# A change to a kernel

A Trainium2 kernel in raw Bass. Each change is traced through the code before it is run; then its result is given, and at the end why.

## The inputs

The reference program's inputs, by name, type and shape:

~~~text
x: float32 [8, 256, 128]
ctx_1024: float32 [8, 512, 128]
mask_Bx1xS2_ik0: int32 [8, 1, 512]
g_xattn: float32 [1]
g_ffn: float32 [1]
L0_xattn_Wq: float32 [128, 128]
L0_xattn_bq: float32 [128]
L0_xattn_Wk: float32 [128, 128]
L0_xattn_bk: float32 [128]
L0_xattn_Wv: float32 [128, 128]
L0_xattn_bv: float32 [128]
L0_xattn_Wo: float32 [128, 128]
L0_xattn_bo: float32 [128]
L0_ffn_router_w: float32 [128, 8]
L0_ffn_gate_proj: float32 [8, 128, 352]
L0_ffn_up_proj: float32 [8, 128, 352]
L0_ffn_down_proj: float32 [8, 352, 128]
~~~

## The kernel

This version passes the check below. Parts that the changes do not touch are left out, as marked.

~~~python
from contextlib import ExitStack
import concourse.bass as bass
from concourse import mybir
F32 = mybir.dt.float32
F32R = mybir.dt.float32r
BF16 = mybir.dt.bfloat16
I32 = mybir.dt.int32
U32 = mybir.dt.uint32
ALU = mybir.AluOpType
ACT = mybir.ActivationFunctionType
AX = mybir.AxisListType
P = 128
D = 128
B, SQ, SK = 8, 256, 512
H, DH = 16, 8
G = 4
BL = H // G
GR = P // G
QT = SQ // P
KT = SK // P
NTOK = B * SQ
TT = NTOK // P
# ... lines 23 to 27 left out
SCALE = float(DH) ** -0.5
EPS = 1e-5
NE, TOPK, F = 8, 2, 352
FC = -(-F // P)
FP = FC * P
REC = D + 1
CAP = NTOK + P
BLANK = NE * CAP
NOWHERE = 2 * TOPK * NTOK
BIG = 3.0e38
def wait(eng, sem, value):
    if isinstance(value, int) and value <= 0:
        return
    eng.wait_ge(sem, value)
def build(nc, x, ctxT, mask, wq, bq, wk, bk, wv, bv, wo, bo, g, wr, wgate, wup, wdown, out):
    ctx = ExitStack()
    with ctx:
        def sb(name, shape, dt=F32):
            return ctx.enter_context(nc.sbuf_tensor(name, shape, dt))
# ... lines 47 to 50 left out
        def sems(prefix, names):
            return {k: sem(prefix + k) for k in names.split()}
        lists = nc.dram_tensor("lists", (BLANK + P, REC), F32).ap()
        places = nc.dram_tensor("places", (TOPK * NTOK, D), F32).ap()
        x_sb = sb("x_sb", [P, TT, D])
        xn = sb("xn", [P, TT, D])
        xnT = sb("xnT", [P, NTOK])
        ident = sb("ident", [P, P])
        before = sb("before", [P, P], BF16)
# ... lines 60 to 70 left out
        tg = sb("tg", [P, 2])
# ... lines 72 to 74 left out
        lows = sb("lows", [P, 2])
        split_q = sb("split_q", [P, 1])
        split_k = sb("split_k", [P, 1])
        sel = sb("sel", [P, H, P], F32R)
        selw = sb("selw", [P, H])
# ... lines 80 to 82 left out
        rstd = sb("rstd", [P, TT])
        varp = sb("varp", [P, TT])
        mask_in = sb("mask_in", [P, B, KT], I32)
        keep = sb("keep", [P, B, KT])
        early = sb("early", [P, 1])
        early_row = sb("early_row", [1, P])
        early_n = sb("early_n", [1, 1], I32)
        iota_e = sb("iota_e", [P, NE])
# ... lines 91 to 96 stand in the diff
        cnt = sb("cnt", [P, NE])
        gap = sb("gap", [P, TT])
        arena_r = att("arena_r", [P, 15360], F32R)
        arena = att("arena", [P, 3400])
        mrows = att("mrows", [P, KT, P])
        q_t = att("q_t", [P, BL, SQ])
        q_hi = att("q_hi", [P, BL, SQ], F32R)
        k_new = att("k_new", [P, BL, P], F32R)
        k_t = att("k_t", [P, BL, P])
        k_hi = att("k_hi", [P, BL, P], F32R)
        mraw = att("mraw", [P, KT, QT, H])
        mall = att("mall", [P, QT, H])
        mhi = att("mhi", [P, QT, H], F32R)
        mm = att("mm", [P, QT, P])
        mT = att("mT", [P, SQ], F32R)
        pt = att("pt", [P, 2, G * SQ])
        den = att("den", [P, SQ])
        ot0 = att("ot0", [P, SQ])
        oT = att("oT", [P, SQ])
        stats2 = att("stats2", [P, QT, 6])
        mv2 = att("mv2", [P, QT, 2])
        var2 = att("var2", [P, QT])
        rstd2 = att("rstd2", [P, QT])
        hrec = att("hrec", [P, 2, QT, TOPK, REC])
        hT = att("hT", [P, SQ])
        logit = att("logit", [P, QT, NE])
        top = att("top", [P, QT, NE])
        topi = att("topi", [P, QT, NE], U32)
        topf = att("topf", [P, QT, TOPK])
        hot = att("hot", [P, QT, TOPK, NE])
        selb = att("selb", [P, QT, NE], BF16)
        pos = att("pos", [P, QT, NE])
        prod = att("prod", [P, QT, TOPK, NE])
        rowf = att("rowf", [P, QT, TOPK])
        rowi = att("rowi", [P, 2, QT, TOPK], U32)
        s_ps = pb("s_ps", [P, 4, 512])
        pv_ps = pb("pv_ps", [P, 512])
        k_ps = pb("k_ps", [P, 512])
        q_ps = pb("q_ps", [P, 512])
        m_ps = pb("m_ps", [P, 512])
# ... lines 137 to 143 stand in the diff
                sp.dma_start(mask_in[:, :, :], mask.rearrange("p (b t) -> p b t", b=B)).then_inc(S["mask"], 16)
                sp.dma_start(x_sb[:, :, :], x.rearrange("(t p) d -> p t d", p=P)).then_inc(S["x"], 16)
                sp.dma_start(wq_sb[:, :, :], wq).then_inc(S["w"], 16)
                sp.dma_start(wk_sb[:, :, :], wk).then_inc(S["w"], 16)
                sp.dma_start(wv_sb[:, :], wv).then_inc(S["w"], 16)
                sp.dma_start(wo_sb[:, :], wo).then_inc(S["w"], 16)
                sp.dma_start(bq_sb[:, :], bq).then_inc(S["w"], 16)
                sp.dma_start(bk_sb[:, :], bk).then_inc(S["w"], 16)
# ... lines 152 to 155 left out
                sp.wait_ge(S["wdz"], 1)
                for a, w in enumerate((wgate, wup)):
                    sp.dma_start(w_lo[:, :, a * F:(a + 1) * F].bitcast(F32),
                                 w.rearrange("e p f -> p e f")).then_inc(S["gu"], 16)
# ... lines 160 to 164 left out
            def _(pool):
# ... lines 166 to 170 left out
                pool.memset(blank[:, D:REC], float(NOWHERE)).then_inc(S["blank"], 1)
                pool.wait_ge(S["ident"], 1)
                pool.affine_select(out=ident[:, :], in_=ident[:, :], compare_op=ALU.not_equal, fill=1.0, base=0,
                                   pattern=[[-1, P]], channel_multiplier=1).then_inc(S["ident_d"], 1)
                pool.wait_ge(S["ones"], 2)
                pool.affine_select(out=before[:, :], in_=before[:, :], compare_op=ALU.is_ge, fill=0.0, base=-1,
                                   pattern=[[1, P]], channel_multiplier=-1).then_inc(S["tri"], 1)
                pool.iota(iota_e[:, :], pattern=[[1, NE]], base=0, channel_multiplier=0,
                          allow_small_or_imprecise_dtypes=True).then_inc(S["base"], 1)
                pool.iota(base_e[:, :], pattern=[[CAP, NE]], base=0, channel_multiplier=0,
                          allow_small_or_imprecise_dtypes=True).then_inc(S["base"], 1)
                pool.iota(cnt[:, :], pattern=[[CAP, NE]], base=0, channel_multiplier=0,
# ... lines 183 to 188 stand in the diff
                pool.tensor_tensor(rstd[:, :], varp[:, :], halves[:, :], ALU.pow).then_inc(S["rs"], 1)
                pool.memset(arena_r[:, 3 * BD // 4:BD].bitcast(F32), 0.0).then_inc(S["zero"], 1)
                pool.memset(mrows[:, :, :], 0.0).then_inc(S["zero"], 1)
                pool.wait_ge(S["blank"], 2)
                pool.dma_start(lists[BLANK:BLANK + P, :], blank[:, :]).then_inc(S["wr"], 16)
                pool.wait_ge(S["wr"], 16)
            @block.scalar
            def _(act):
                act.wait_ge(S["g"], 32)
                act.activation(tg[:, :], tg_in[:, :], ACT.Tanh).then_inc(S["tg"], 1)
                for c in range(NTOK // 512):
                    act.wait_ge(S["xT_ps"], c + 1)
                    act.activation(xnT[:, c * 512:(c + 1) * 512], s_ps[:, c, :], ACT.Copy).then_inc(S["xT"], 1)
            @block.vector
            def _(dve):
                dve.memset(wd_sb[F - (FC - 1) * P:P, :, FC - 1, :], 0.0).then_inc(S["wdz"], 1)
                dve.memset(mm[:, :, :], 0.0)
                dve.memset(arena[:, :], 0.0).then_inc(S["zero"], 1)
                dve.wait_ge(S["mask"], 16)
                dve.tensor_scalar(keep[:, :, :], mask_in[:, :, :], 0.0, None, ALU.not_equal).then_inc(S["keep"], 1)
                dve.wait_ge(S["keep"], 1)
                dve.tensor_reduce(early[:, :], keep[:, :, 0:KT - 1], AX.XY, ALU.max).then_inc(S["early"], 1)
# ... lines 211 to 217 left out
                dve.tensor_scalar(varp[:, :], mv[:, :, 1], EPS, None, ALU.add).then_inc(S["var"], 1)
                dve.wait_ge(S["ident_d"], 1)
                iv = ident[:, :].rearrange("p (g r) -> p g r", g=G)
                dve.tensor_reduce(lows[:, 0:1], iv[:, :, 2 * DH:3 * DH], AX.XY, ALU.add).then_inc(S["lows"], 1)
                dve.tensor_reduce(lows[:, 1:2], iv[:, :, DH:2 * DH], AX.XY, ALU.add).then_inc(S["lows"], 1)
                dve.tensor_tensor(selw[:, :], ident[:, 0:H], ident[:, H:2 * H], ALU.add).then_inc(S["selw"], 1)
                dve.wait_ge(S["lows"], 2)
                dve.tensor_scalar(split_q[:, :], lows[:, 0:1], -1.0, None, ALU.mult).then_inc(S["split"], 1)
                dve.tensor_scalar(split_k[:, :], lows[:, 1:2], -1.0, None, ALU.mult).then_inc(S["split"], 1)
                dve.wait_ge(S["selw"], 1)
                dve.tensor_copy(sel[:, :, :], selw[:, :].unsqueeze(2).broadcast_to([P, H, P])).then_inc(S["sel"], 1)
                dve.wait_ge(S["early_ps"], 1)
                dve.tensor_reduce(early_n[:, :], m_ps[0:1, 0:P], AX.X, ALU.max).then_inc(S["early_n"], 1)
                dve.wait_ge(S["rs"], 1)
                for t in range(TT):
                    dve.tensor_scalar(xn[:, t, :], x_sb[:, t, :], mv[:, t, 0:1], rstd[:, t:t + 1],
                                      ALU.subtract, ALU.mult).then_inc(S["ln"], 1)
                dve.wait_ge(S["ln"], TT)
                dve.wait_ge(S["tg"], 1)
                dve.scalar_tensor_tensor(out=x_sb[:, :, :], in0=bo_sb[:, :].unsqueeze(1).broadcast_to([P, TT, D]),
                                         scalar=tg[:, 0:1], in1=x_sb[:, :, :], op0=ALU.mult,
                                         op1=ALU.add).then_inc(S["xb"], 1)
            @block.tensor
            def _(pe):
                pe.wait_ge(S["ident_d"], 1)
                pe.wait_ge(S["early"], 1)
                pe.transpose(m_ps[0:1, 0:P], early[:, :], ident[:, :]).then_inc(S["early_ps"], 1)
                for t in range(TT):
                    pe.wait_ge(S["ln"], t + 1)
                    tr = pe.transpose(s_ps[:, t // 4, (t % 4) * P:(t % 4 + 1) * P], xn[:, t, :], ident[:, :])
                    if t % 4 == 3:
                        tr.then_inc(S["xT_ps"], 1)
# ... lines 250 to 252 left out
        T = sems("b_", "q_ps q_ev q_hi q_spl k_ps k_ev k_hi k_spl mrow v_ps v_ev dn s1 mx mall mhi mlo mm "
                 "mT_ps mT s2 ex pv den ot oT y x2 r_st r_mv r_var r_rs r_h r_hd r_dest r_hT_ps r_hT r_lg_ps "
                 "r_lg r_top r_ti r_tf r_hot r_sel r_gap r_rk_ps r_pos r_prod r_row r_cnt r_rowi w_hi w_lo")
        r_sent = [sem(f"b_sent{u}") for u in range(2)]
# ... lines 257 to 260 left out
        def attention(nt, depth):
# ... lines 262 to 273 left out
            qbd = part(arena_r, at, (depth, BL, G, SQ))
            kbd = part(arena_r, at, (2, BL, G, P))
            assert at[0] <= BD
            qd = part(arena_r, at, (depth, BL, SQ))
            kd = part(arena_r, at, (depth, nt, BL, P))
            assert at[0] <= arena_r.shape[1]
            at = [0]
            ctx_in = part(arena, at, (depth, nt * P))
            vn = part(arena, at, (depth, nt, BL * VSTEP))
            dn = part(arena, at, (depth, nt, BL * DSTEP))
            mrow = mrows[:, 0:depth * nt, :].rearrange("p (u n) k -> p u n k", u=depth)
            assert at[0] <= arena.shape[1]
            U = BL * nt
            def drive(eng, general, iteration):
                if depth == 1:
                    general((0, 0, 0))
                    with eng.Fori(1, B) as n:
                        general((n, n, 0))
                    return
                def row(n, i, u, off):
                    if isinstance(n, int) and not 0 <= n + off < B:
# ... lines 295 to 300 left out
                with eng.Fori(1, B // 2 - 1) as i:
                    run(i * 2, i, 0)
                    run(i * 2 + 1, i, 1)
                for n in range(B - 2, B + 1):
# ... lines 305 to 310 left out
            def sync_(sp):
                def load(at):
                    n, i, u = at
                    wait(sp, T["v_ps"], nt * (n - depth + 1))
                    sp.dma_start(ctx_in[:, u, :],
                                 ctxT[bass.ds(n * P, P), (KT - nt) * P:KT * P]).then_inc(ctx_s[u], 16)
# ... lines 317 to 327 left out
                def k_copy(at, kt):
                    n, i, u = at
                    wait(sp, T["s2"], U * (n - depth + 1))
                    settle(sp)
                    sp.dma_start(kd[:, u, kt, :, :].bitcast(F32), k_new[:, :, :].bitcast(F32)).then_inc(k_cp[u], 16)
                def q_groups(at):
# ... lines 334 to 336 left out
                    wait(sp, T["s2"], U * (n - depth + 1))
# ... lines 338 to 343 left out
                    for kt in range(nt):
                        k_groups(at, kt)
                        k_copy(at, kt)
                    q_groups(at)
                def iteration(on):
                    on(2, load)
                    on(2, k_groups, 0)
# ... lines 351 to 356 stand in the diff
                    pool.tensor_tensor(rstd2[:, :], var2[:, :], halves[:, 0:QT], ALU.pow).then_inc(T["r_rs"], 1)
                def send(at):
                    n, i, u = at
                    pool.wait_ge(T["r_rowi"], n + 1)
                    pool.wait_ge(T["r_hd"], n + 1)
                    settle(pool)
                    for t in range(QT):
                        for k in range(TOPK):
                            pool.indirect_dma_start(
                                lists, bass.IndirectOffsetOnAxis(ap=rowi[:, u, t, k:k + 1], axis=0),
                                hrec[:, u, t, k, :], None, bounds_check=BLANK - 1,
                                oob_is_err=False).then_inc(r_sent[u], 16)
                def w_low(at):
                    n = at[0]
                    pool.wait_ge(T["w_hi"], n + 1)
                    pool.tensor_tensor(w_lo[:, bass.ds(n, 1), :], w_lo[:, bass.ds(n, 1), :].bitcast(F32),
# ... lines 373 to 387 stand in the diff
                    act.wait_ge(T["q_ps"], n * 2 + (r + 1))
                    if r == 0:
                        wait(act, T["q_spl"], n)
                    for j in (2 * r, 2 * r + 1):
                        act.activation(q_t[:, j, :], q_ps[:, (j % 2) * SQ:(j % 2 + 1) * SQ], ACT.Identity,
                                       bias=bq_sb[:, j:j + 1]).then_inc(T["q_ev"], 1)
                    if r == 1:
                        act.wait_ge(T["q_ev"], (n + 1) * BL)
                        act.activation(q_hi[:, :, :], q_t[:, :, :], ACT.Copy).then_inc(T["q_hi"], 1)
# ... lines 397 to 425 left out
                def w_high(at):
                    act.wait_ge(S["gu"], 32)
                    act.activation(w_hi[:, bass.ds(at[0], 1), :], w_lo[:, bass.ds(at[0], 1), :].bitcast(F32),
                                   ACT.Copy).then_inc(T["w_hi"], 1)
                def general(at):
                    q_out(at, 0)
                    q_out(at, 1)
                    for kt in range(nt):
                        k_out(at, kt)
                    mT_out(at)
# ... lines 436 to 443 stand in the diff
                    on(0, exps, 0)
                    on(2, q_out, 1)
                    on(0, exps, 1)
                    on(2, k_out, 0)
                    on(0, exps, 2)
                    on(-1, hT_out)
                    on(0, exps, 3)
                    on(1, mT_out)
                    on(0, w_high)
                drive(act, general, iteration)
            def vector_(dve):
                def kept(at):
                    return keep[:, bass.ds(at[0], 1), KT - nt:KT].rearrange("p a t -> p (a t)")
                def mask_rows(at):
                    n, i, u = at
                    wait(dve, T["k_ps"], nt * (n - depth + 1))
                    dve.tensor_scalar(mrow[:, u, :, :].rearrange("p n (g r) -> p n g r", g=G)[:, :, :, MASK_ROW],
                                      kept(at).unsqueeze(2).broadcast_to([P, nt, G]), 1.0, -MASKED, ALU.subtract,
                                      ALU.mult).then_inc(T["mrow"], 1)
                def ones_in(at):
                    n, i, u = at
                    wait(dve, T["pv"], U * (n - depth + 1))
                    settle(dve)
                    dve.tensor_copy(dn[:, u, :, :].rearrange("p n (j c) -> p n j c", j=BL)[:, :, :, 0:DH],
                                    kept(at).unsqueeze(2).unsqueeze(3).broadcast_to([P, nt, BL, DH])
                                    ).then_inc(T["dn"], 1)
                def q_split(at):
                    n, i, u = at
                    dve.wait_ge(T["q_hi"], n + 1)
                    wait(dve, T["s1"], U * (n - depth + 1))
                    if not (isinstance(n, int) and n < depth):
                        dve.wait_ge(q_bd[u], i * 64)
                    dve.scalar_tensor_tensor(out=qd[:, u, :, :], in0=q_hi[:, :, :], scalar=split_q[:, :],
                                             in1=q_t[:, :, :], op0=ALU.mult, op1=ALU.add).then_inc(T["q_spl"], 1)
                def k_split(at, kt):
# ... lines 479 to 481 left out
                    if nt == 1 and not (isinstance(n, int) and n == 0):
# ... lines 483 to 488 left out
                    elif nt > 1 and not (isinstance(n, int) and n == 0):
                        dve.wait_ge(k_bd[1], n * (nt // 2) * 64)
                        dve.wait_ge(k_cp[0], m * 16)
                    dve.scalar_tensor_tensor(out=k_new[:, :, :], in0=k_hi[:, :, :], scalar=split_k[:, :],
                                             in1=k_t[:, :, :], op0=ALU.mult, op1=ALU.add).then_inc(T["k_spl"], 1)
                def v_out(at, kt):
                    n, i, u = at
                    dve.wait_ge(T["v_ps"], n * nt + (kt + 1))
                    wait(dve, T["pv"], U * (n - depth + 1))
                    vv = vn[:, u, kt, :].rearrange("p (j c) -> p j c", j=BL)[:, :, 0:G * GR]
                    vv = vv.rearrange("p j (g c) -> p j g c", g=G)[:, :, :, 0:DH]
                    dve.tensor_scalar(vv, q_ps[:, 0:P].rearrange("p (j g d) -> p j g d", j=BL, g=G),
                                      kept(at)[:, kt:kt + 1], None, ALU.mult).then_inc(T["v_ev"], 1)
                def most(at, v):
# ... lines 503 to 507 left out
                    dve.tensor_reduce(mraw[:, kt, :, j * G:(j + 1) * G],
                                      s1_ps[:, :, :].rearrange("p a (g k) -> p a g k", g=G),
                                      AX.X, ALU.max).then_inc(T["mx"], 1)
                def most_all(at):
# ... lines 512 to 516 left out
                    else:
                        greatest = mall
                        dve.tensor_reduce(mall[:, :, :], mraw[:, 0:nt, :, :].rearrange("p n a h -> p a h n"), AX.X,
# ... lines 520 to 522 left out
                    dve.tensor_scalar(mhi[:, :, :], greatest[:, :, :], -1.0, None, ALU.mult).then_inc(T["mhi"], 1)
                    dve.wait_ge(T["mhi"], n + 1)
                    wait(dve, T["mT_ps"], n)
                    low = dve.scalar_tensor_tensor(out=mm[:, :, H:2 * H], in0=greatest[:, :, :], scalar=-1.0,
                                                   in1=mhi[:, :, :], op0=ALU.mult, op1=ALU.subtract)
                    low.then_inc(T["mlo"], 1)
                    dve.tensor_copy(mm[:, :, 0:H], mhi[:, :, :]).then_inc(T["mm"], 1)
                def divide(at):
# ... lines 531 to 536 left out
                    dve.tensor_tensor(ot0[:, :], pv_ps[:, 0:SQ], den[:, :], ALU.mult).then_inc(T["ot"], 1)
                def residual(at):
                    n = at[0]
                    dve.wait_ge(T["y"], n + 1)
                    for t in range(QT):
                        k = n * QT + t
                        dve.scalar_tensor_tensor(out=xn[:, bass.ds(k, 1), :],
                                                 in0=pv_ps[:, t * P:(t + 1) * P].unsqueeze(1),
                                                 scalar=tg[:, 0:1], in1=x_sb[:, bass.ds(k, 1), :], op0=ALU.mult,
                                                 op1=ALU.add).then_inc(T["x2"], 1)
                def sent_before(at):
                    n, i, u = at
                    if not (isinstance(n, int) and n < depth):
                        dve.wait_ge(r_sent[u], i * QT * TOPK * 16)
                        settle(dve)
                def deviations(at):
                    n, i, u = at
                    dve.wait_ge(T["x2"], (n + 1) * QT)
                    for t in range(QT):
                        wait(dve, T["r_mv"], n * QT)
                        settle(dve)
                        dve.bn_stats(stats2[:, t, :],
                                     xn[:, bass.ds(n * QT + t, 1), :].rearrange("p a d -> p (a d)")
# ... lines 560 to 567 left out
                    dve.tensor_scalar(var2[:, :], mv2[:, :, 1], EPS, None, ALU.add).then_inc(T["r_var"], 1)
                def records(at):
                    n, i, u = at
                    dve.wait_ge(T["r_rs"], n + 1)
                    for t in range(QT):
                        dve.tensor_scalar(hrec[:, u, t, :, 0:D],
                                          xn[:, bass.ds(n * QT + t, 1), :].broadcast_to([P, TOPK, D]),
                                          mv2[:, t, 0:1], rstd2[:, t:t + 1], ALU.subtract,
                                          ALU.mult).then_inc(T["r_h"], 1)
                    wait(dve, T["r_dest"], n)
                    dve.tensor_copy(hrec[:, u, :, :, D:REC], dest[:, :, :].unsqueeze(3)).then_inc(T["r_hd"], 1)
                    dve.wait_ge(T["r_hd"], n + 1)
                    dve.tensor_scalar(dest[:, :, :], dest[:, :, :], float(SQ), None,
                                      ALU.add).then_inc(T["r_dest"], 1)
# ... lines 582 to 587 left out
                def choices(at):
# ... lines 589 to 600 left out
                    dve.tensor_tensor(gap[:, bass.ds(n * QT, QT)], top[:, :, 1], top[:, :, 0],
                                      ALU.subtract).then_inc(T["r_gap"], 1)
                    dve.wait_ge(T["r_ti"], (n + 1) * QT)
                    wait(dve, T["r_hot"], n)
                    dve.tensor_copy(topf[:, :, :], topi[:, :, 0:TOPK]).then_inc(T["r_tf"], 1)
# ... lines 606 to 608 left out
                    dve.tensor_tensor(hot[:, :, :, :],
                                      iota_e[:, :].unsqueeze(1).unsqueeze(1).broadcast_to([P, QT, TOPK, NE]),
                                      topf[:, :, :].unsqueeze(3).broadcast_to([P, QT, TOPK, NE]),
# ... lines 612 to 614 left out
                    dve.tensor_tensor(selb[:, :, :], hot[:, :, 0, :], hot[:, :, 1, :],
                                      ALU.add).then_inc(T["r_sel"], 1)
                def ranks(at):
                    n, i, u = at
                    dve.wait_ge(T["r_rk_ps"], n + 1)
                    wait(dve, T["r_cnt"], n)
                    r0 = SQ + QT * NE
                    dve.tensor_tensor(pos[:, :, :], m_ps[:, r0:r0 + QT * NE].rearrange("p (t e) -> p t e", t=QT),
                                      cnt[:, :].unsqueeze(1).broadcast_to([P, QT, NE]),
                                      ALU.add).then_inc(T["r_pos"], 1)
                    dve.wait_ge(T["r_pos"], n + 1)
                    dve.tensor_tensor(cnt[:, :], cnt[:, :], m_ps[:, r0 + QT * NE:r0 + (QT + 1) * NE],
                                      ALU.add).then_inc(T["r_cnt"], 1)
                    wait(dve, T["r_row"], n)
                    dve.tensor_tensor(prod[:, :, :, :], hot[:, :, :, :],
                                      pos[:, :, :].unsqueeze(2).broadcast_to([P, QT, TOPK, NE]),
                                      ALU.mult).then_inc(T["r_prod"], 1)
                    dve.wait_ge(T["r_prod"], n + 1)
                    wait(dve, T["r_rowi"], n)
                    dve.tensor_reduce(rowf[:, :, :], prod[:, :, :, :], AX.X, ALU.add).then_inc(T["r_row"], 1)
                    dve.wait_ge(T["r_row"], n + 1)
                    dve.tensor_copy(rowi[:, u, :, :], rowf[:, :, :]).then_inc(T["r_rowi"], 1)
                def general(at):
# ... lines 638 to 640 left out
                    for kt in range(nt):
                        k_split(at, kt)
                        v_out(at, kt)
                        for j in range(BL):
                            most(at, kt * BL + j)
# ... lines 646 to 648 left out
                    sent_before(at)
                    for part_ in (deviations, records, logits_out, choices, ranks):
                        part_(at)
                def iteration(on):
                    on(2, mask_rows)
                    on(1, ones_in)
                    on(-1, residual)
                    on(-1, deviations)
# ... lines 657 to 664 stand in the diff
                    on(1, most, 3)
                    on(1, most_all)
                    on(-1, choices)
                    on(0, sent_before)
                    on(0, divide)
                    on(-1, ranks)
                drive(dve, general, iteration)
            def tensor_(pe):
                def q_project(at, r):
                    n = at[0]
                    if r == 0:
                        wait(pe, T["v_ev"], n * nt if depth == 1 else n - 1)
                    wait(pe, T["q_ev"], n * BL + 2 * r)
                    for j in (2 * r, 2 * r + 1):
                        mmi = pe.matmul(q_ps[:, (j % 2) * SQ:(j % 2 + 1) * SQ], wq_sb[:, j, :],
                                        xnT[:, bass.ds(n * SQ, SQ)], start=True, stop=True)
# ... lines 681 to 692 left out
                def v_project(at, kt):
                    n, i, u = at
                    ahead = n + 1 if depth == 1 else min(n + 2, B) if isinstance(n, int) else n + 2
# ... lines 696 to 712 left out
                def turn_most(at):
# ... lines 714 to 716 left out
                    wait(pe, T["r_lg"], n - 1 if depth == 2 else n)
                    if depth == 1:
                        wait(pe, T["r_cnt"], n)
# ... lines 720 to 722 left out
                def by_key(at, m):
# ... lines 724 to 730 left out
                    for a in range(2):
# ... lines 732 to 734 left out
                        for gr in (2 * a, 2 * a + 1):
                            mmi = pe.matmul(o[:, (gr % 2) * SQ:(gr % 2 + 1) * SQ], sel[:, j * G + gr, :],
# ... lines 737 to 761 left out
                def turn_rows(at):
                    pe.wait_ge(T["r_h"], (at[0] + 1) * QT)
                    wait(pe, T["r_cnt"], at[0])
# ... lines 765 to 773 left out
                def rank(at):
# ... lines 775 to 777 left out
                    if depth == 2:
                        pe.wait_ge(T["mT"], min(n + 3, B) if isinstance(n, int) else n + 3)
# ... lines 780 to 829 left out
                    on(-1, rank)
                drive(pe, general, iteration)
            return sync_, gpsimd_, scalar_, vector_, tensor_
        general = attention(KT, 1)
        short = attention(1, 2)
        def choose(eng, k):
            n = eng.value_load(early_n[0:1, 0:1], min_val=0, max_val=1)
            with eng.If(n == 0):
# ... lines 838 to 843 stand in the diff
                choose(sp, 0)
            @block.gpsimd
            def _(pool):
                choose(pool, 1)
            @block.scalar
            def _(act):
                choose(act, 2)
# ... lines 851 to 880 stand in the diff
        silu = sb("silu", [P, 2, F])
        acts = sb("acts", [P, 2, FP])
# ... lines 883 to 890 stand in the diff
            for s in range(NB):
                step(s, 0, s)
            with eng.Fori(1, rounds) as i:
                for u in range(NB):
                    step(i * NB + u, i, u)
            for s in range(NT, NT + last):
                step(s, s // NB, s % NB)
        def tile_at(s, i, u, lag):
            if isinstance(s, int) and not 0 <= s - lag < NT:
                return None
            return s - lag, (i if u >= lag else i - 1), (u - lag) % NB
        xT_ps = q_ps
        aT_ps = m_ps
        y_ps = k_ps
        with nc.Block() as block:
            @block.sync
            def _(sp):
                sp.wait_ge(E["tab"], 4)
                def step(s, i, u):
                    if isinstance(s, int) and s == FT:
                        sp.wait_ge(E["fill"], NE * 16)
                    row = sp.value_load(ti[0:1, bass.ds(s, 1)], min_val=0, max_val=BLANK)
                    wait(sp, E["y"], s - NB + 1)
                    wait(sp, E["di"], s - NB + 1)
                    sp.dma_start(rec[:, u, :], lists[bass.ds(row, P), :]).then_inc(rec_s[u], 16)
                steps(sp, step, 0, NT // NB - 1)
                for u in range(NB):
# ... lines 918 to 927 stand in the diff
                                            blank[:, :], None, bounds_check=BLANK - 1,
                                            oob_is_err=False).then_inc(E["fill"], 16)
                def step(s, i, u):
                    pool.wait_ge(E["y"], s + 1)
                    pool.wait_ge(E["di"], s + 1)
                    settle(pool)
                    pool.indirect_dma_start(places, bass.IndirectOffsetOnAxis(ap=desti[:, u:u + 1], axis=0),
                                            yrow[:, u, :], None, bounds_check=TOPK * NTOK - 1,
                                            oob_is_err=False).then_inc(sent[u], 16)
                steps(pool, step, 0)
                for u in range(NB):
                    pool.wait_ge(sent[u], NT // NB * 16)
            @block.scalar
            def _(act):
                def step(s, i, u):
                    if at := tile_at(s, i, u, 0):
                        n = at[0]
                        act.wait_ge(E["xT_ps"], n + 1)
                        wait(act, E["gu"], n - 1)
                        act.activation(x_hi[:, u % 2, :], xT_ps[:, 0:P], ACT.Copy).then_inc(E["x_hi"], 1)
                    if at := tile_at(s, i, u, 1):
                        n, _, v = at
                        act.wait_ge(E["gu"], n + 1)
                        wait(act, E["acts"], n - 1)
                        act.activation(silu[:, v % 2, :], s_ps[:, 2 * (v % 2), 0:F],
                                       ACT.Silu).then_inc(E["silu"], 1)
                    if at := tile_at(s, i, u, 2):
                        n, _, v = at
                        act.wait_ge(E["aT_ps"], n + 1)
                        wait(act, E["y_ps"], n - 1)
                        act.activation(actsT[:, v % 2, :], aT_ps[:, 0:FP], ACT.Copy).then_inc(E["aT"], 1)
                steps(act, step, 2)
# ... lines 960 to 1002 stand in the diff
                        n = at[0]
                        wait(dve, sent[u], i * 16)
                        dve.wait_ge(E["x_hi"], n + 1)
                        wait(dve, E["gu"], n - 1)
                        dve.tensor_tensor(x_lo[:, u % 2, :], xT_ps[:, 0:P], x_hi[:, u % 2, :],
                                          ALU.subtract).then_inc(E["x_lo"], 1)
                    if at := tile_at(s, i, u, 1):
                        n, _, v = at
                        dve.wait_ge(E["silu"], n + 1)
                        wait(dve, E["aT_ps"], n - 1)
                        dve.tensor_tensor(acts[:, v % 2, 0:F], silu[:, v % 2, :], s_ps[:, 2 * (v % 2) + 1, 0:F],
                                          ALU.mult).then_inc(E["acts"], 1)
                    if at := tile_at(s, i, u, 3):
                        n, _, v = at
                        dve.wait_ge(E["y_ps"], n + 1)
                        dve.tensor_copy(desti[:, v:v + 1], rec[:, v, D:REC]).then_inc(E["di"], 1)
                        dve.tensor_copy(yrow[:, v, :], y_ps[:, 0:D]).then_inc(E["y"], 1)
# ... lines 1020 to 1026 stand in the diff
                        wait(pe, E["x_lo"], n)
# ... lines 1028 to 1034 stand in the diff
                            for a in range(2):
                                mmi = pe.matmul(s_ps[:, 2 * (v % 2) + a, 0:F], xs[:, v % 2, :],
                                                ws[:, bass.ds(e, 1), a * F:(a + 1) * F].rearrange("p a f -> p (a f)"),
                                                start=(k == 0), stop=(k == 2))
                        mmi.then_inc(E["gu"], 1)
                    if at := tile_at(s, i, u, 2):
                        n, _, v = at
                        pe.wait_ge(E["acts"], n + 1)
                        wait(pe, E["aT"], n)
                        for c in range(FC):
                            mmi = pe.transpose(aT_ps[:, c * P:(c + 1) * P], acts[:, v % 2, c * P:(c + 1) * P],
                                               ident[:, :])
# ... lines 1047 to 1053 stand in the diff
                            mmi = pe.matmul(y_ps[:, 0:D], actsT[:, v % 2, c * P:(c + 1) * P],
                                            wd_sb[:, bass.ds(e, 1), c, :].rearrange("p a d -> p (a d)"),
                                            start=(c == 0), stop=(c == FC - 1))
                        mmi.then_inc(E["y_ps"], 1)
                pe.wait_ge(E["tab"], 4)
                pe.wait_ge(S["wd"], FC * 16)
                steps(pe, step, 3)
        C = sems("c_", "ed e1 w1 w2 wg1 wg2 s out")
# ... lines 1062 to 1068 left out
        wg = sb("wg", [P, TOPK, TT])
        y0 = x_sb
        y1 = xnT[:, :].rearrange("p (t d) -> p t d", t=TT)
        with nc.Block() as block:
            @block.sync
            def _(sp):
                for c in range(NCH):
                    for k, dst in enumerate((y0, y1)):
                        r = k * NTOK + c * CT * P
                        sp.dma_start(dst[:, c * CT:(c + 1) * CT, :],
                                     places[r:r + CT * P, :].rearrange("(t p) d -> p t d", p=P)).then_inc(got[c], 16)
                for c in range(NCH):
                    sp.wait_ge(C["s"], TOPK * CT * (c + 1))
# ... lines 1082 to 1088 left out
            def _(dve):
                dve.wait_ge(C["ed"], 1)
                dve.tensor_scalar(e1[:, :], ed[:, :], 1.0, None, ALU.add).then_inc(C["e1"], 1)
# ... lines 1092 to 1094 left out
                dve.tensor_tensor(w2[:, :], w1[:, :], ed[:, :], ALU.mult).then_inc(C["w2"], 1)
                dve.tensor_scalar(wg[:, 0, :], w1[:, :], tg[:, 1:2], None, ALU.mult).then_inc(C["wg1"], 1)
                dve.wait_ge(C["w2"], 1)
                dve.tensor_scalar(wg[:, 1, :], w2[:, :], tg[:, 1:2], None, ALU.mult).then_inc(C["wg2"], 1)
# ... lines 1099 to 1101 left out
                for c in range(NCH):
                    dve.wait_ge(got[c], 32)
                    for k, y in enumerate((y0, y1)):
                        if k:
                            dve.wait_ge(C["s"], n)
                        for t in range(c * CT, (c + 1) * CT):
                            dve.scalar_tensor_tensor(out=xn[:, t, :], in0=y[:, t, :], scalar=wg[:, k, t:t + 1],
                                                     in1=xn[:, t, :], op0=ALU.mult, op1=ALU.add).then_inc(C["s"], 1)
                            n += 1
def kernel(x, ctx_1024, mask_Bx1xS2_ik0, g_xattn, g_ffn, L0_xattn_Wq, L0_xattn_bq, L0_xattn_Wk, L0_xattn_bk,
# ... lines 1112 to 1127 left out
    arrays = {
        "x": np.asarray(x).reshape(NTOK, D),
        "ctxT": np.ascontiguousarray(np.asarray(ctx_1024).transpose(0, 2, 1)).reshape(B * D, SK),
        "mask": np.ascontiguousarray(np.asarray(mask_Bx1xS2_ik0).reshape(B, KT, P).transpose(2, 0, 1)).reshape(P, B * KT),
# ... lines 1132 to 1145 left out
    aps["out"] = nc.dram_tensor("out_x", (NTOK, D), F32, kind="ExternalOutput").ap()
    build(nc, **aps)
    r = run_bass_kernel_spmd(nc, [{"in_" + k: a for k, a in arrays.items()}], core_ids=[0])
    return r.results[0]["out_x"].reshape(B, SQ, D)
~~~

## The check

Each version is built for the chip and then run in the instruction-level simulator with its race detector on. The run must end, and the outputs must be finite and agree with the reference within bounds. A version can fail by a data race, a semaphore race, a deadlock, NaN or inf, wrong values, a read of memory that it has not written, or a refusal by the build. The simulator fills memory that was never written with NaN and refuses most reads of bytes that still belong to an earlier tile.

## Change 1, to the kernel above

~~~diff
--- before.py
+++ after.py
@@ -91,6 +91,26 @@
         base_e = sb("base_e", [P, NE])
         dest = sb("dest", [P, QT, TOPK])
         blank = sb("blank", [P, REC])
+        FT = TOPK * NTOK // P
+        NT = FT + NE
+        NB = 8
+        tile_i = sb("tile_i", [P, FT])
+        part_i = sb("part_i", [P, 1])
+        lane_e = sb("lane_e", [P, NE])
+        lane_i = sb("lane_i", [P, NE], U32)
+        used = sb("used", [P, NE])
+        usedi = sb("usedi", [P, NE], I32)
+        tilesi = sb("tilesi", [P, NE], I32)
+        tiles = sb("tiles", [P, NE])
+        ends = sb("ends", [P, NE])
+        past = sb("past", [P, FT, NE])
+        skip = sb("skip", [P, FT, NE])
+        te = sb("te", [P, FT])
+        ts_ = sb("ts_", [P, FT])
+        tb = sb("tb", [P, FT])
+        ti = sb("ti", [P, NT], I32)
+        tw = sb("tw", [P, NT], I32)
+        t0 = sb("t0", [P, FT])
         attention_memory = ctx.enter_context(ExitStack())
         def att(name, shape, dt=F32):
             return attention_memory.enter_context(nc.sbuf_tensor(name, shape, dt))
@@ -137,7 +157,7 @@
         s1_ps = s_ps[:, 0:2, :]
         s2_ps = s_ps[:, 2:4, :].rearrange("p a b -> p (a b)")
         S = sems("a_", "x mask w g wd wr halves rows ident ident_d tri ones blank st mv var rs ln "
-                 "xT_ps xT tg xb keep early early_ps early_n lows split selw sel gu zero base wdz")
+                 "xT_ps xT tg xb keep early early_ps early_n lows split selw sel gu zero iota base wdz")
         with nc.Block() as block:
             @block.sync
             def _(sp):
@@ -183,6 +203,10 @@
                           allow_small_or_imprecise_dtypes=True).then_inc(S["base"], 1)
                 pool.iota(dest[:, :, :], pattern=[[P, QT], [NTOK, TOPK]], base=0, channel_multiplier=1,
                           allow_small_or_imprecise_dtypes=True).then_inc(S["base"], 1)
+                pool.iota(tile_i[:, :], pattern=[[1, FT]], base=0, channel_multiplier=0,
+                          allow_small_or_imprecise_dtypes=True).then_inc(S["iota"], 1)
+                pool.iota(part_i[:, :], pattern=[[0, 1]], base=0, channel_multiplier=1,
+                          allow_small_or_imprecise_dtypes=True).then_inc(S["iota"], 1)
                 pool.memset(arena_r[:, 0:3 * BD // 4].bitcast(F32), 0.0).then_inc(S["zero"], 1)
                 pool.wait_ge(S["halves"], 1)
                 pool.wait_ge(S["var"], 1)
@@ -351,6 +375,8 @@
                     on(2, k_copy, 0)
                     on(2, q_groups)
                 drive(sp, general, iteration)
+                for u in range(depth):
+                    sp.wait_ge(r_sent[u], B // depth * QT * TOPK * 16)
             def gpsimd_(pool):
                 def deviations(at):
                     pool.wait_ge(T["r_var"], at[0] + 1)
@@ -373,15 +399,13 @@
                                        w_hi[:, bass.ds(n, 1), :].bitcast(F32), ALU.subtract).then_inc(T["w_lo"], 1)
                 def general(at):
                     deviations(at)
+                    w_low(at)
                     send(at)
-                    w_low(at)
                 def iteration(on):
                     on(-1, deviations)
+                    on(-1, w_low)
                     on(-1, send)
-                    on(0, w_low)
                 drive(pool, general, iteration)
-                for u in range(depth):
-                    pool.wait_ge(r_sent[u], B // depth * QT * TOPK * 16)
             def scalar_(act):
                 def q_out(at, r):
                     n = at[0]
@@ -436,8 +460,8 @@
                     for m in range(U):
                         exps(at, m)
                     bias_v(at)
+                    w_high(at)
                     hT_out(at)
-                    w_high(at)
                 def iteration(on):
                     on(2, q_out, 0)
                     on(-1, bias_v)
@@ -657,8 +681,8 @@
                     on(1, most, 0)
                     on(-1, records)
                     on(1, v_out, 0)
+                    on(1, most, 1)
                     on(2, q_split)
-                    on(1, most, 1)
                     on(1, most, 2)
                     on(2, k_split, 0)
                     on(-1, logits_out)
@@ -838,6 +862,8 @@
                 short[k](eng)
             with eng.Else():
                 general[k](eng)
+        E = sems("e_", "lane lanei fill used usedi tilesi tiles ends past skip te ts tb t0 tab "
+                 "az xT_ps x_hi x_lo gu silu acts aT_ps aT y_ps y di")
         with nc.Block() as block:
             @block.sync
             def _(sp):
@@ -851,30 +877,48 @@
             @block.vector
             def _(dve):
                 choose(dve, 3)
+                dve.wait_ge(T["r_cnt"], B)
+                dve.wait_ge(S["iota"], 2)
+                dve.tensor_scalar(lane_e[:, :], cnt[:, :], part_i[:, :], None, ALU.add).then_inc(E["lane"], 1)
+                dve.wait_ge(E["lane"], 1)
+                dve.tensor_copy(lane_i[:, :], lane_e[:, :]).then_inc(E["lanei"], 1)
+                dve.tensor_tensor(used[:, :], cnt[:, :], base_e[:, :], ALU.subtract).then_inc(E["used"], 1)
+                dve.wait_ge(E["used"], 1)
+                dve.tensor_copy(usedi[:, :], used[:, :]).then_inc(E["usedi"], 1)
+                dve.wait_ge(E["usedi"], 1)
+                dve.tensor_single_scalar(tilesi[:, :], usedi[:, :], 7, ALU.arith_shift_right).then_inc(E["tilesi"], 1)
+                dve.wait_ge(E["tilesi"], 1)
+                dve.tensor_copy(tiles[:, :], tilesi[:, :]).then_inc(E["tiles"], 1)
+                dve.wait_ge(E["tiles"], 1)
+                dve.scalar_tensor_tensor(out=ti[:, FT:NT], in0=tiles[:, :], scalar=float(P), in1=base_e[:, :],
+                                         op0=ALU.mult, op1=ALU.add).then_inc(E["tab"], 1)
+                dve.tensor_copy(tw[:, FT:NT], iota_e[:, :]).then_inc(E["tab"], 1)
+                dve.tensor_tensor_scan(ends[:, :], tiles[:, :], tiles[:, :], 0.0, ALU.add,
+                                       ALU.bypass).then_inc(E["ends"], 1)
+                dve.wait_ge(E["ends"], 1)
+                dve.tensor_tensor(past[:, :, :], tile_i[:, :].unsqueeze(2).broadcast_to([P, FT, NE]),
+                                  ends[:, :].unsqueeze(1).broadcast_to([P, FT, NE]), ALU.is_ge).then_inc(E["past"], 1)
+                dve.wait_ge(E["past"], 1)
+                dve.tensor_tensor(skip[:, :, :], past[:, :, :],
+                                  tiles[:, :].unsqueeze(1).broadcast_to([P, FT, NE]), ALU.mult).then_inc(E["skip"], 1)
+                dve.tensor_reduce(te[:, :], past[:, :, :], AX.X, ALU.add).then_inc(E["te"], 1)
+                dve.wait_ge(E["skip"], 1)
+                dve.tensor_reduce(ts_[:, :], skip[:, :, :], AX.X, ALU.add).then_inc(E["ts"], 1)
+                dve.wait_ge(E["ts"], 1)
+                dve.wait_ge(E["te"], 1)
+                dve.tensor_tensor(tb[:, :], tile_i[:, :], ts_[:, :], ALU.subtract).then_inc(E["tb"], 1)
+                dve.tensor_scalar(t0[:, :], te[:, :], float(CAP), None, ALU.mult).then_inc(E["t0"], 1)
+                dve.wait_ge(E["tb"], 1)
+                dve.wait_ge(E["t0"], 1)
+                dve.scalar_tensor_tensor(out=tb[:, :], in0=tb[:, :], scalar=float(P), in1=t0[:, :], op0=ALU.mult,
+                                         op1=ALU.add).then_inc(E["tb"], 1)
+                dve.wait_ge(E["tb"], 2)
+                dve.tensor_scalar(ti[:, 0:FT], tb[:, :], float(BLANK), None, ALU.min).then_inc(E["tab"], 1)
+                dve.tensor_scalar(tw[:, 0:FT], te[:, :], float(NE - 1), None, ALU.min).then_inc(E["tab"], 1)
             @block.tensor
             def _(pe):
                 choose(pe, 4)
         attention_memory.close()
-        FT = TOPK * NTOK // P
-        NT = FT + NE
-        NB = 8
-        tile_i = sb("tile_i", [P, FT])
-        part_i = sb("part_i", [P, 1])
-        lane_e = sb("lane_e", [P, NE])
-        lane_i = sb("lane_i", [P, NE], U32)
-        used = sb("used", [P, NE])
-        usedi = sb("usedi", [P, NE], I32)
-        tilesi = sb("tilesi", [P, NE], I32)
-        tiles = sb("tiles", [P, NE])
-        ends = sb("ends", [P, NE])
-        past = sb("past", [P, FT, NE])
-        skip = sb("skip", [P, FT, NE])
-        te = sb("te", [P, FT])
-        ts_ = sb("ts_", [P, FT])
-        tb = sb("tb", [P, FT])
-        ti = sb("ti", [P, NT], I32)
-        tw = sb("tw", [P, NT], I32)
-        t0 = sb("t0", [P, FT])
         rec = sb("rec", [P, NB, REC])
         x_hi = sb("x_hi", [P, 2, P], F32R)
         x_lo = sb("x_lo", [P, 2, P], F32R)
@@ -883,8 +927,6 @@
         actsT = sb("actsT", [P, 2, FP])
         yrow = sb("yrow", [P, NB, D])
         desti = sb("desti", [P, NB], U32)
-        E = sems("e_", "iota lane lanei fill used usedi tilesi tiles ends past skip te ts tb t0 tab "
-                 "az xT_ps x_hi x_lo gu silu acts aT_ps aT y_ps y di")
         rec_s = [sem(f"e_rec{u}") for u in range(NB)]
         sent = [sem(f"e_sent{u}") for u in range(NB)]
         def steps(eng, step, last, rounds=NT // NB):
@@ -918,10 +960,6 @@
                     step(FT + u, FT // NB, u)
             @block.gpsimd
             def _(pool):
-                pool.iota(tile_i[:, :], pattern=[[1, FT]], base=0, channel_multiplier=0,
-                          allow_small_or_imprecise_dtypes=True).then_inc(E["iota"], 1)
-                pool.iota(part_i[:, :], pattern=[[0, 1]], base=0, channel_multiplier=1,
-                          allow_small_or_imprecise_dtypes=True).then_inc(E["iota"], 1)
                 pool.wait_ge(E["lanei"], 1)
                 for e in range(NE):
                     pool.indirect_dma_start(lists, bass.IndirectOffsetOnAxis(ap=lane_i[:, e:e + 1], axis=0),
@@ -960,43 +998,6 @@
             @block.vector
             def _(dve):
                 dve.memset(acts[:, :, F:FP], 0.0).then_inc(E["az"], 1)
-                dve.wait_ge(E["iota"], 2)
-                dve.tensor_scalar(lane_e[:, :], cnt[:, :], part_i[:, :], None, ALU.add).then_inc(E["lane"], 1)
-                dve.wait_ge(E["lane"], 1)
-                dve.tensor_copy(lane_i[:, :], lane_e[:, :]).then_inc(E["lanei"], 1)
-                dve.tensor_tensor(used[:, :], cnt[:, :], base_e[:, :], ALU.subtract).then_inc(E["used"], 1)
-                dve.wait_ge(E["used"], 1)
-                dve.tensor_copy(usedi[:, :], used[:, :]).then_inc(E["usedi"], 1)
-                dve.wait_ge(E["usedi"], 1)
-                dve.tensor_single_scalar(tilesi[:, :], usedi[:, :], 7, ALU.arith_shift_right).then_inc(E["tilesi"], 1)
-                dve.wait_ge(E["tilesi"], 1)
-                dve.tensor_copy(tiles[:, :], tilesi[:, :]).then_inc(E["tiles"], 1)
-                dve.wait_ge(E["tiles"], 1)
-                dve.scalar_tensor_tensor(out=ti[:, FT:NT], in0=tiles[:, :], scalar=float(P), in1=base_e[:, :],
-                                         op0=ALU.mult, op1=ALU.add).then_inc(E["tab"], 1)
-                dve.tensor_copy(tw[:, FT:NT], iota_e[:, :]).then_inc(E["tab"], 1)
-                dve.tensor_tensor_scan(ends[:, :], tiles[:, :], tiles[:, :], 0.0, ALU.add,
-                                       ALU.bypass).then_inc(E["ends"], 1)
-                dve.wait_ge(E["ends"], 1)
-                dve.tensor_tensor(past[:, :, :], tile_i[:, :].unsqueeze(2).broadcast_to([P, FT, NE]),
-                                  ends[:, :].unsqueeze(1).broadcast_to([P, FT, NE]), ALU.is_ge).then_inc(E["past"], 1)
-                dve.wait_ge(E["past"], 1)
-                dve.tensor_tensor(skip[:, :, :], past[:, :, :],
-                                  tiles[:, :].unsqueeze(1).broadcast_to([P, FT, NE]), ALU.mult).then_inc(E["skip"], 1)
-                dve.tensor_reduce(te[:, :], past[:, :, :], AX.X, ALU.add).then_inc(E["te"], 1)
-                dve.wait_ge(E["skip"], 1)
-                dve.tensor_reduce(ts_[:, :], skip[:, :, :], AX.X, ALU.add).then_inc(E["ts"], 1)
-                dve.wait_ge(E["ts"], 1)
-                dve.wait_ge(E["te"], 1)
-                dve.tensor_tensor(tb[:, :], tile_i[:, :], ts_[:, :], ALU.subtract).then_inc(E["tb"], 1)
-                dve.tensor_scalar(t0[:, :], te[:, :], float(CAP), None, ALU.mult).then_inc(E["t0"], 1)
-                dve.wait_ge(E["tb"], 1)
-                dve.wait_ge(E["t0"], 1)
-                dve.scalar_tensor_tensor(out=tb[:, :], in0=tb[:, :], scalar=float(P), in1=t0[:, :], op0=ALU.mult,
-                                         op1=ALU.add).then_inc(E["tb"], 1)
-                dve.wait_ge(E["tb"], 2)
-                dve.tensor_scalar(ti[:, 0:FT], tb[:, :], float(BLANK), None, ALU.min).then_inc(E["tab"], 1)
-                dve.tensor_scalar(tw[:, 0:FT], te[:, :], float(NE - 1), None, ALU.min).then_inc(E["tab"], 1)
                 dve.wait_ge(E["az"], 1)
                 def step(s, i, u):
                     if at := tile_at(s, i, u, 0):
@@ -1020,7 +1021,12 @@
                 steps(dve, step, 3)
             @block.tensor
             def _(pe):
+                experts = []
                 def step(s, i, u):
+                    if u == 0:
+                        experts[:] = [pe.value_load(tw[0:1, bass.ds(t, 1)], min_val=0, max_val=NE - 1)
+                                      if not (isinstance(t, int) and not 0 <= t < NT) else None
+                                      for t in (s - 3 + k for k in range(NB + 2))]
                     if at := tile_at(s, i, u, 0):
                         n, r, _ = at
                         pe.wait_ge(rec_s[u], (r + 1) * 16)
@@ -1028,7 +1034,7 @@
                         pe.transpose(xT_ps[:, 0:P], rec[:, u, 0:D], ident[:, :]).then_inc(E["xT_ps"], 1)
                     if at := tile_at(s, i, u, 1):
                         n, _, v = at
-                        e = pe.value_load(tw[0:1, bass.ds(n, 1)], min_val=0, max_val=NE - 1)
+                        e = experts[u + 2]
                         pe.wait_ge(E["x_lo"], n + 1)
                         wait(pe, E["acts"], n - 1)
                         for k, (xs, ws) in enumerate(((x_hi, w_hi), (x_hi, w_lo), (x_lo, w_hi))):
@@ -1047,7 +1053,7 @@
                         mmi.then_inc(E["aT_ps"], 1)
                     if at := tile_at(s, i, u, 3):
                         n, _, v = at
-                        e = pe.value_load(tw[0:1, bass.ds(n, 1)], min_val=0, max_val=NE - 1)
+                        e = experts[u]
                         pe.wait_ge(E["aT"], n + 1)
                         wait(pe, E["y"], n)
                         for c in range(FC):
~~~

### Trace

1. Hunks in order.
- a: 17 small tables (`tile_i` to `t0`) move from after `attention_memory.close()` to before the `att` tensors.
- b: semaphore `iota` joins the `a_` set.
- c: the pool iotas for `tile_i` and `part_i` move to the first block.
- d: the final `r_sent[u]` waits move from pool to sync.
- e: `w_low` goes before `send`, with lag -1 instead of 0 in the short path.
- f: `w_high` goes before `hT_out` in the general path.
- g: `most(1)` goes before `q_split`.
- h: the `E` semaphores are created earlier.
- i: the table arithmetic moves behind `choose(dve, 3)`.
- j: PE loads ten expert numbers per round into `experts` and indexes `experts[u + 2]` and `experts[u]`.

2. Hunk j. The window holds tiles `s - 3 + k`, k = 0..9, taken at u = 0. At s = 0 it is -3..6, and the negative tiles give `None`. At s = 1, `at` with lag 1 is tile 0 and `experts[3]` is -3+3 = 0. At s = 3, lag 3 gives tile 0, `experts[3]`, again 0. In the middle, i = 2, u = 7: s = 23, the base is 13, tile 22 is index 9 and tile 20 is index 7. At i = 4 the largest tile loaded is 29+9 = 38, below NT = 40. In the tail s = 40..42 the base is 37; s = 40 uses index 2 (tile 39) and index 0 (tile 37); s = 42 uses index 2 (tile 39). `pe.wait_ge(E["tab"], 4)` precedes the loads. The numbers agree. Ten live values need ten PE registers plus loop state; no printed line sets that limit.

3. Hunks c and i. `dve.wait_ge(S["iota"], 2)` covers both pool iotas. `cnt` is incremented on DVE once per `ranks`; with B = 8 rows in either path `T["r_cnt"]` ends at 8, and the new wait is `T["r_cnt"], B`. `base_e` and `iota_e` are written by pool iotas under `S["base"]`; they precede the two new iotas, and the final `ranks`/`choices` already depend on hot tables from `iota_e`. These are whole-tensor writes in the first block, and their readers come after that block's end. The chain `used`, `usedi`, `tilesi`, `tiles`, `ends`, `past`, `skip`, `tb` keeps each wait. `E["tab"]` receives four increments, and the readers are in the next block. No order is lost.

4. Hunk d. Can `hrec` be freed while a send is in flight? General: 8 rows × 2 × 2 × 16 = 512 on `r_sent[0]`. Short: 4 × 4 × 16 = 256 on each slot. Sync waits for `B // depth * QT * TOPK * 16`, thus 512 or 256, the full totals. The block end then comes for sync as well as pool, so reuse of `hrec` and the fills into `lists` come after it. The Trainium skill's DMA page says only the full count means all data landed, and the full count is used.

5. Hunks e and f. Could pool stall before `send`? `w_low(n)` waits `T["w_hi"] >= n + 1`. In the general path ACT issues `w_high(n)` before `hT_out(n)` and waits only for `S["gu"] >= 32`, DMAs from the first block. In the short path `w_high(n)` is in iteration n and `w_low(n)` in iteration n+1, so the value has been produced by an ACT stream that does not need this row's `send`. The last trip n = B gives row 7 with `w_hi` = 8. No cycle.

6. Hunk g. `q_split` of row n+2 needs `q_hi` of n+2; `most(1)` belongs to row n+1, whose `qd` slot was split one iteration earlier. ACT waits `q_spl` only for the next row's `q_out`. The PE order around `by_key` is left out; the printed lines show no wait of `most(1)` on the new row's split.

7. Hunk a, space. The tables now live together with attention memory. New bytes per partition: `tile_i` 128, `part_i` 4, seven [P, 8] tables 224, `past` 1024, `skip` 1024, `te`/`ts_`/`tb` 384, `ti`/`tw` 320, `t0` 128: 3236.

8. Attention memory: `arena_r` 61440, `arena` 13600, `mrows` 2048, `q_t`+`q_hi` 8192, three k buffers 6144, `mraw` 512, `mall`+`mhi` 256, `mm` 1024, `mT` 1024, `pt` 8192, `den`+`ot0`+`oT` 3072, statistics 80, `hrec` 4128, `hT` 1024, router tables 608. Sum 111344.

9. Lasting memory with printed declarations: `x_sb`, `xn`, `xnT` 24576, `ident` 512, `before` 256, `sel` 8192, `early_row` 512, `blank` 516, the rest 656 (`selw`, `rstd`, `varp`, `mask_in`, `keep`, `gap` and smaller). Sum 35220. Declarations left out, sized by their printed uses: `w_hi` and `w_lo` at 8 × 704 × 4 = 22528 each, `wd_sb` 8 × 3 × 128 × 4 = 12288, `wq_sb` and `wk_sb` 2048 each, `wv_sb`, `wo_sb`, `bo_sb` 512 each, and about 950 for the ones matrix, biases, gates, `halves`, `stats` and `mv`. About 63.9 KB in all, 63884 bytes.

10. Before the change: 111344 + 35220 + 63884 = 210448. The Trainium skill's SBUF page gives 224 KiB minus 16 KiB of descriptor scratch, 208 KiB = 212992. So about 2544 bytes were free. After: 210448 + 3236 = 213684, about 692 over. The old placement avoided this, since the tables took space released by `attention_memory.close()`. Could a hidden size be smaller by 692? The large ones are fixed by printed slices, and the small ones total under 1 KB. The constructor line, which could alter the scratch, is left out.

11. Weighing. Ordering, counts and indices hold. The riskiest new overlap, the freed `hrec`, is closed by sync's `r_sent` wait. The one finding is the allocation peak, met at build on every schedule: an `att` tensor near the end would find no room. The doubt is the exact usable limit. The forecast is a build refusal for space.

Verdict before the run: the build refuses it (chance of passing: 35 in 100).

### Result

The version was refused by the build.

~~~text
AssertionError: ran out of SBUF while allocating tensor hT (dt.float32[128, 256]); need 1024B, have 384B (base=228960, top=229344)
  line 1153, in kernel: build(nc, **aps)
  line 141, in build: hT = att("hT", [P, SQ])
  line 116, in att: return attention_memory.enter_context(nc.sbuf_tensor(name, shape, dt))
~~~

## Trying a fix

Step 11 found this allocation peak, though its limit was wrong: `hT` needs 1024 bytes, 384 remain between base 228960 and top 229344. Later `att` tensors need 640 more, so the shortage is 1280. Only `past` and `skip` are large; finished `x_sb` rows can hold both.

~~~diff
--- before.py
+++ after.py
@@ -104,6 +104,6 @@
         tiles = sb("tiles", [P, NE])
         ends = sb("ends", [P, NE])
-        past = sb("past", [P, FT, NE])
-        skip = sb("skip", [P, FT, NE])
+        past = x_sb[:, 0:2, :].rearrange("p t d -> p (t d)").rearrange("p (f e) -> p f e", e=NE)
+        skip = x_sb[:, 2:4, :].rearrange("p t d -> p (t d)").rearrange("p (f e) -> p f e", e=NE)
         te = sb("te", [P, FT])
         ts_ = sb("ts_", [P, FT])
~~~

Removing 2048 bytes covers the 1280 missing and leaves 768. Each view has 2 × 128 = 32 × 8 elements. DVE's last `deviations` waits for all `x2` increments, so residual reads precede the table writes; `y0` is loaded two blocks later. The main risk is a second fault hidden by the refusal: PE registers for ten expert numbers, or an order resting on left-out lines of the reordered streams. Chance of passing: 77 in 100.

The patched version passed the check.

The run confirms the placement, not each reordered stream or the ten loads alone (the patched version was not run on a chip). The patch cures the fault for the check. The old rows in `x_sb[:, 0:4, :]` must have no reader after the table writes; that no left-out line reads them is not printed, so it rests on the passing run. The message's 229344 is an end address, and 229344 - 16384 is 32 below 212992. "640 more" and "1280" assume 32-byte rounding; bare sizes give 608 and 1248.

## Why change 1 failed

The deciding rule is one fixed top for all tensors alive at once, and it comes from the message. Before the change the seventeen tables were declared after `attention_memory.close()`, in released space, so their bytes and the `att` bytes never counted together.

On a chip. The build refuses this version, so no program exists and nothing reaches a chip.

The trace in hindsight. The forecast was right, and for the real cause. Steps 7 to 10 decided it; the 3236 and 111344 recount exactly.

Step 10 is false in two figures: "about 2544 bytes were free" should be 2016, and "about 692 over" should be 1248, both with the tensors behind `hT` unpadded. The 556 missing from the second lie in step 9's sizes for left-out declarations, in rounding or in the limit. Step 9's "about 950" does not match its own total: 63884 leaves 908 after 62976.

Step 10's 212992 rests on the SBUF page. The message's top lies 32 bytes below 224 KiB, and no message line shows where the scratch lies.

The result shows that hidden sizes did not save the room. The register limit of step 2 is closed for the build by the patched version, which keeps the ten loads.

To carry over. When a change moves declarations from behind an `ExitStack` close to before the tensors it releases, add their bytes to the peak of everything then live and compare with the room left, counting the tensors declared afterwards too.
